# A change to a kernel

A Trainium2 kernel in raw Bass. Each change is traced through the code before it is run; then its result is given, and at the end why.

## The inputs

From the reference program:

~~~python
kernel_name = 'mk_early_fusion_d1_tok_img768_r4_0cab35'
~~~

The reference program's inputs, by name, type and shape:

~~~text
x: float32 [4, 3, 96, 96]
txt: float32 [4, 512, 192]
L0_tok_W: float32 [192, 768]
L0_tok_b: float32 [192]
L0_tok_class_token: float32 [1, 192]
L0_tok_pos_embedding: float32 [37, 192]
L0_attn_w_qkv: float32 [192, 576]
L0_attn_b_qkv: float32 [576]
L0_attn_w_out: float32 [192, 192]
L0_attn_b_out: float32 [192]
L0_attn_w_mem: float32 [192, 192]
L0_attn_b_mem: float32 [192]
L0_attn_memory: float32 [1, 64, 192]
L0_ffn_router_w: float32 [8, 192]
L0_ffn_w1: float32 [8, 192, 768]
L0_ffn_w2: float32 [8, 768, 192]
~~~

## The kernel

This version passes the check below. Parts that the changes do not touch are left out, as marked.

~~~python
from contextlib import ExitStack
import concourse.bass as bass
from concourse import mybir
from concourse.alu_op_type import AluOpType as ALU
F32 = mybir.dt.float32
BF16 = mybir.dt.bfloat16
U32 = mybir.dt.uint32
I32 = mybir.dt.int32
F32R = mybir.dt.float32r
ACT = mybir.ActivationFunctionType
AX = mybir.AxisListType.X
P = 128
B = 4
D = 192
DL = D - P
H, HD = 12, 16
NPATCH = 36
NIMG = NPATCH + 1
NTXT = 512
T = NIMG + NTXT
TT = 5
NT = B * TT
# ... lines 23 to 25 left out
GH = 4
G = H // GH
# ... lines 28 to 32 left out
QC = 183
NC = T // QC
VW = 32
NE, DFF, TOPK = 8, 768, 2
FC = DFF // P
SLOT_TILES = (B * T * TOPK + NE * (P - 1)) // P
EXP_TILES = (B * T + P - 1) // P
# ... lines 40 to 46 stand in the diff
R = 3
PB = 4
C_ID, C_TRI, C_ONE = 0, P, 2 * P
C_PREF = 3 * P
C_TAU = C_PREF + NE
C_K = C_TAU + SLOT_TILES
# ... lines 53 to 69 stand in the diff
        "rstd": 2.0, "ln2": 0.3, "ln2T": 0.3, "router": 0.4, "whi": 2.0, "wload": 0.5}
LAG = 0.21
MODE = 0.11
# ... lines 73 to 84 left out
def needs(s):
    kind, i = s[0], s[1]
    batch = G * NC * TT
# ... lines 88 to 114 left out
    if kind == "value":
        return [("exp", i)] + ([("keep", i // TT - 1)] if i % TT == 0 and i else [])
    if kind == "keep":
        b = i // (G * NC)
# ... lines 119 to 126 stand in the diff
    if kind == "ln2":
        return [("rstd", i // TT)]
    return [(before[kind], i)] if kind in before else []
class Clocks:
# ... lines 131 to 133 left out
        self.at = {("refined", 0): 0.0}
    def on(self, engine, cost, ready=0.0):
        self.now[engine] = max(self.now[engine], ready) + cost
        return self.now[engine]
    def ready(self, s):
        when = 0.0
        for k in needs(s):
            if k not in self.at:
                return None
            if not (s[0] == "score" and k[0] == "value"):
                when = max(when, self.at[k])
        return when
    def idle(self, s):
        when, i = self.ready(s), s[1]
# ... lines 148 to 155 left out
    def issue(self, s):
        kind, i, at, on = s[0], s[1], self.at, self.on
        when, end, done = self.ready(s), None, None
# ... lines 159 to 174 left out
        elif kind in ("ln1", "ln2"):
# ... lines 176 to 178 left out
        elif kind in ("xT", "attT", "ln2T"):
# ... lines 180 to 182 left out
        elif kind in ("qk", "v"):
# ... lines 184 to 213 left out
        elif kind == "rstd":
            at[s] = on("DVE", 0.9, on("ACT", 3.2, on("DVE", 0.25)))
# ... lines 216 to 224 stand in the diff
def plan():
    front = lambda b: [("ln1", b * TT), ("ln1", b * TT + 1), ("xT", b * TT)] + [s for t in range(TT + 1) for s in (
# ... lines 227 to 231 left out
    merge = lambda b: [s for t in range(TT + 2) for s in (
# ... lines 233 to 235 left out
    gate = lambda b: [("rstd", b)] + [s for t in range(TT + 2) for s in (
# ... lines 237 to 239 left out
    units, NG = TT * NC, B * G
    scores, values, images, maxes, rest, loads, weights = streams = [[] for _ in range(7)]
    def spread(stream, stages, start, end):
        cost = [WORK.get(s[0], 0.1) for s in stages]
        done = 0.0
        for s, c in zip(stages, cost):
            stream.append((start + (end - start) * (done + c / 2) / sum(cost), s))
            done += c
# ... lines 248 to 255 left out
    spread(images, [s for b in range(1, B) for s in [("img", b)] + [("moments", b * TT + t) for t in range(TT)]] +
           [("first", 1)], -20.0, -12.0)
# ... lines 258 to 262 left out
    for b in range(B):
        at = b * G * units
        if b + 1 < B:
            spread(rest, front(b + 1), at, at + units * (1 + PHASE) - LEAD)
# ... lines 267 to 278 stand in the diff
        due = min(x for x, _, _ in first)
        choice = [(clocks.idle(s) + PULL * (x - due), x, n, s) for x, n, s in first
                  if x <= due + AHEAD and clocks.idle(s) is not None]
        _, _, n, s = min(choice)
# ... lines 283 to 291 stand in the diff
        "maxT": "A", "norm": "D", "attT": "A", "proj": "D", "ln2T": "A", "router": "D", "rank": "DD"}
def ring_plan():
    place, drains, count = {}, [], {"A": 0, "D": 0}
    for s in [("mem",), ("img", 0), ("memT",)] + ORDER + [("rank",)]:
        for part, who in enumerate(JOBS.get(s[0], "")):
# ... lines 297 to 301 left out
def build(nc, a, out):
    ctx = ExitStack()
    sb = lambda name, shape, dt=F32: ctx.enter_context(nc.sbuf_tensor(name, shape, dt))
    sem = lambda name: ctx.enter_context(nc.semaphore(name))
    with ctx:
        cst = sb("cst", [P, C_N])
        ident, tri, ones = cst[:, C_ID:C_ID + P], cst[:, C_TRI:C_TRI + P], cst[:, C_ONE:C_ONE + P]
        identb = sb("identb", [P, P], BF16)
# ... lines 310 to 316 stand in the diff
        xl = ctx.enter_context(top("xl", [P, 2, 2 * P], F32R))
        yb = ctx.enter_context(top("yb", [P, 2, D]))
        hg = ctx.enter_context(top("hg", [P, 2, DFF]))
        hTh = ctx.enter_context(top("hTh", [P, 2, DFF], F32R))
        hTl = ctx.enter_context(top("hTl", [P, 2, DFF], F32R))
# ... lines 322 to 346 left out
        oh = sb("oh", [P, 2, NT, NE])
        w8 = sb("w8", [P, NT, NE])
        w8b = sb("w8b", [P, NT, NE])
        posn = sb("posn", [P, NT, NE])
        both = sb("both", [P, NT, NE])
        m12 = sb("m12", [P, 2, NT])
# ... lines 353 to 371 stand in the diff
        row1 = sb("row1", [P, SLOT_TILES])
# ... lines 373 to 379 stand in the diff
            for sl in range(2):
                qst.append(asb(f"qst{sl}", [P, H, T], BF16))
                kst.append(asb(f"kst{sl}", [P, H, KEYS], BF16))
                val.append(asb(f"val{sl}", [P, 6, H, VW]))
                if sl == 0:
                    qk = asb("qk", [P, 2, 2 * D])
# ... lines 386 to 403 stand in the diff
        ring = [rings[:, i, :] for i in range(R)]
        swap = nc.dram_tensor("parts_transposed", (B, 2 * D, 3, KEYS), BF16, kind="Internal").ap()
# ... lines 406 to 412 stand in the diff
        s_dr = {"A": sem("s_drain_act"), "D": sem("s_drain_dve")}
        s_chain = sem("s_chain")
        s_achain = sem("s_achain")
        s_const = sem("s_const")
        s_var, s_r0 = sem("s_var"), sem("s_r0")
        s_xn = sem("s_xn")
# ... lines 419 to 422 left out
        s_swap = sem("s_swap_stored")
        s_load = [sem(f"s_stacked_group{j}") for j in range(G)]
        s_neg = sem("s_neg")
        s_mrow = sem("s_mrow")
        s_moff = sem("s_moff")
        s_score, s_exp, s_value, s_keep = sem("s_score"), sem("s_exp"), sem("s_value"), sem("s_keep")
        s_att = sem("s_att")
        s_ln2 = sem("s_ln2")
        s_shift, s_p = sem("s_shift"), sem("s_p")
# ... lines 432 to 438 stand in the diff
        s_mx, s_mxT = sem("s_slot_xT_ps"), sem("s_slot_xT")
        s_h, s_g, s_hTp = sem("s_hidden"), sem("s_gelu"), sem("s_hiddenT_ps")
        s_hThi, s_hT = sem("s_hiddenT_high"), sem("s_hiddenT")
        s_y, s_ysum, s_ysb = sem("s_y"), sem("s_y_sum"), sem("s_y_sbuf")
        s_acc = sem("s_accumulated")
        W = DFF // 2
        N_CONST = 14
        def bank(key):
            return ring[PLACE[key] % R]
        def job_free(eng, key):
            k = PLACE[key] - R
            if k >= 0:
                who, n = DRAINS[k]
                eng.wait_ge(s_dr[who], n)
        def job_done(eng, key):
            eng.wait_ge(s_ring, PLACE[key] + 1)
# ... lines 455 to 460 stand in the diff
        @block.sync
        def _(sp):
            sp.dma_start(cst[:], a["cst"]).then_inc(ld_cst, 16)
            def load(dst, src, done):
                sp.dma_start(dst[0][:], a[src][0:P, :]).then_inc(done, 16)
                sp.dma_start(dst[1][:], a[src][P:P + dst[1].shape[0], :]).then_inc(done, 16)
# ... lines 467 to 485 left out
            for s in ORDER:
# ... lines 487 to 509 left out
                elif s[0] == "ln2":
# ... lines 511 to 514 left out
                    sp.wait_ge(s_ln2, i + 1)
                    sp.dma_start(out[r:r + n, :], h_all[0:n, i, :]).then_inc(s_hst, 16)
                    sp.dma_start(xrow[r:r + n, 0:D], xn[0:n, i, :]).then_inc(s_xst, 16)
# ... lines 518 to 533 stand in the diff
                (v[:], 0.0), (v[:, 0:TT - 1, :, HD:HD + 1], 1.0),
                (v[0:NIMG, TT - 1:TT, :, HD:HD + 1], 1.0), (v[MEM:P, TT:TT + 1, :, HD:HD + 1], 1.0))] + [
                     (xT[1][DL:DL + 1, :, :], 1.0), (qk[0:MEM, 0, 0:D], 0.0), (mv[:], 1.0), (mx[:], 0.0),
                     (mt[:], 0.0), (logit[:], 0.0)]
            for k, (dst, v) in enumerate(fills):
                pool.memset(dst, v).then_inc(s_const, 1)
                pool.wait_ge(s_const, k + 1)
            steps = [0]
            def link(ins):
# ... lines 543 to 548 stand in the diff
                    _, i, step = s
                    n = rows_of(i % TT)
                    high, middle, low = (qkp[0:n, i % 2, part, :] for part in range(3))
# ... lines 552 to 556 left out
                    else:
                        link(pool.tensor_copy(middle, rest[0:n, :]))
                        link(pool.tensor_tensor(low, rest[0:n, :], middle, ALU.subtract))
# ... lines 560 to 597 stand in the diff
                pool.wait_ge(s_ysb, i + 1)
                if i == 0:
                    pool.wait_ge(s_hst, 16 * (NT + 1))
# ... lines 601 to 607 left out
        def _(act):
# ... lines 609 to 642 left out
            for s in ORDER:
# ... lines 644 to 681 left out
                elif kind == "score":
                    n = s[1]
                    act.wait_ge(s_score, n + 1)
                    if n >= PB:
                        act.wait_ge(s_value, n - PB + 1)
                    act.activation(pr[:, n % PB], psS[:, n % 2, :, 0:2 * QC], ACT.Exp, scale=HD ** -0.5).then_inc(s_exp, 1)
                elif kind == "keep":
                    c = s[1]
                    g, q = divmod(c, NC)
                    b = g // G
# ... lines 692 to 698 stand in the diff
                    act.activation(w8b[:], w8[:], ACT.Exp).then_inc(s_p, 1)
# ... lines 700 to 721 stand in the diff
                act.wait_ge(s_h, i + 1)
                act.wait_ge(s_hTp, i - 1) if not isinstance(i, int) or i >= 2 else None
                act.activation(hg[:, cur, :].rearrange("p (a f) -> p a f", a=2), psS[:, cur, :, 0:W], ACT.Gelu_apprx_tanh).then_inc(s_g, 1)
            def high(i, cur):
                act.wait_ge(s_hTp, i + 1)
                act.wait_ge(s_y, i - 1) if not isinstance(i, int) or i >= 2 else None
                for half in range(2):
                    act.activation(hTh[:, cur, half * W:(half + 1) * W], ring[1 + half][:, 0:W], ACT.Copy).then_inc(s_hThi, 1)
            def result(i, cur):
                act.wait_ge(s_ysum, i + 1)
                act.wait_ge(s_acc, 16 * i - 16) if not isinstance(i, int) or i >= 2 else None
# ... lines 733 to 738 stand in the diff
                    gelu(i + 1, 1 - cur)
# ... lines 740 to 749 left out
        def _(pe):
# ... lines 751 to 784 left out
            for s in ORDER:
# ... lines 786 to 854 left out
                elif kind == "value":
# ... lines 856 to 873 left out
                    ins.then_inc(s_value, 1)
                elif kind == "norm":
                    l = s[2]
                    if t == 0:
                        pe.wait_ge(s_keep, (b + 1) * G * NC)
# ... lines 879 to 885 stand in the diff
                    job_free(pe, s + (0,))
                    transpose2(bank(s + (0,)), att[0:n, i % 2, :], n).then_inc(s_ring, 1)
                elif kind == "proj":
                    drained(pe, ("attT", i, 0))
                    job_free(pe, s + (0,))
                    group(bank(s + (0,))[0:n, 0:D], [(xT[k][:, i % 2, 0:n], wout[k][:]) for k in range(2)]).then_inc(s_ring, 1)
                elif kind == "ln2T":
                    pe.wait_ge(s_ln2, i + 1)
                    job_free(pe, s + (0,))
                    transpose2(bank(s + (0,)), xn[0:n, i, :], n).then_inc(s_ring, 1)
                elif kind == "router":
                    drained(pe, ("ln2T", i, 0))
                    job_free(pe, s + (0,))
# ... lines 899 to 913 stand in the diff
                return pe.value_load(tex[0:1, bass.ds(i, 1)], min_val=0, max_val=NE - 1)
            def slot_T(i, cur, pair, down_next=False):
                pe.wait_ge(s_mxT, 1) if isinstance(i, int) and i == 1 else None
                pe.wait_ge(s_x[cur], 16 * (pair + 1))
                pe.transpose(ring[0][:, 0:P], mx_in[:, cur, 0:P], ident)
                if down_next:
                    pe.wait_ge(s_hT, 2 * i - 3)
# ... lines 921 to 932 stand in the diff
                for c in range(FC):
                    ins = pe.transpose(ring[1 + c // 3][:, (c % 3) * P:(c % 3 + 1) * P], hg[:, cur, c * P:(c + 1) * P], ident)
                ins.then_inc(s_hTp, 1)
            def down(i, cur, e):
# ... lines 937 to 950 stand in the diff
            up(0, 0, load_expert(0))
# ... lines 952 to 957 stand in the diff
                    e, e2 = load_expert(i), load_expert(i + 2)
                    slot_T(i + 2, u, pair + 1, True)
# ... lines 960 to 969 left out
        def _(dve):
            steps = [0]
            def link(ins):
                steps[0] += 1
                ins.then_inc(s_chain, 1)
                dve.wait_ge(s_chain, steps[0])
# ... lines 976 to 1080 left out
                    dve.tensor_tensor(prod[0:n, l], src[:, :, :, 0:HD], r, ALU.mult).then_inc(s_dr["D"], 1)
# ... lines 1082 to 1091 left out
                    dve.tensor_tensor(h_all[0:n, i, :], bank(s + (0,))[0:n, 0:D], h_all[0:n, i, :], ALU.add).then_inc(s_dr["D"], 1)
# ... lines 1093 to 1102 left out
                    dve.tensor_copy(logit[0:n, i, :], bank(s + (0,))[0:n, 0:NE]).then_inc(s_dr["D"], 1)
            drained(dve, ("router", NT - 1, 0))
            wide = lambda x: x.rearrange("p (i o) -> p i o", o=1).to_broadcast([P, NT, NE])
            pref = cst[:, C_PREF:C_PREF + NE].rearrange("p (o e) -> p o e", o=1).to_broadcast([P, NT, NE])
            work = logit
            for c in range(2):
# ... lines 1109 to 1114 left out
                if c == 0:
                    link(dve.tensor_scalar(w8b[:], oh[:, 0], -3.0e38, None, ALU.mult))
# ... lines 1117 to 1202 stand in the diff
                dve.tensor_copy(xh[:, cur, :], ring[0][:, 0:2 * P]).then_inc(s_xh, 1)
                dve.wait_ge(s_xh, i + 1)
                dve.tensor_tensor(xl[:, cur, :], ring[0][:, 0:2 * P], xh[:, cur, :], ALU.subtract).then_inc(s_mxT, 1)
            def low(i, cur):
                for half in range(2):
                    cols = slice(half * W, (half + 1) * W)
# ... lines 1209 to 1211 left out
            def total(i, cur):
# ... lines 1213 to 1232 left out
def kernel(x, txt, L0_tok_W, L0_tok_b, L0_tok_class_token, L0_tok_pos_embedding, L0_attn_w_qkv, L0_attn_b_qkv,
# ... lines 1234 to 1243 left out
    patchT = np.zeros((PC, P, B, NIMG), x.dtype)
    patchT[:, :, :, 1:] = pt.reshape(PC, P, B, NPATCH)
# ... lines 1246 to 1255 stand in the diff
    cst[0, C_SEL] = 1
    cst[1, C_SEL + 1:C_SEL + NIMG] = 1
# ... lines 1258 to 1266 stand in the diff
    mem = f(L0_attn_memory)[0]
    arrays = {
# ... lines 1269 to 1284 left out
    ins, aps = {}, {}
# ... lines 1286 to 1293 left out
~~~

## The check

Each version is built for the chip and then run in the instruction-level simulator with its race detector on. The run must end, and the outputs must be finite and agree with the reference within bounds. A version can fail by a data race, a semaphore race, a deadlock, NaN or inf, wrong values, a read of memory that it has not written, or a refusal by the build. The simulator fills memory that was never written with NaN and refuses most reads of bytes that still belong to an earlier tile.

## Change 1, to the kernel above

~~~diff
--- before.py
+++ after.py
@@ -40,7 +40,8 @@
 EPS = 1e-5
 NROWS = B * T + P
 HOTS = 10
-SW = 1536
+STEP = 1.5 * P * 2.0 ** 23
+SW = 1152
 Q_PARTS, K_PARTS = (0, 0, 0, 1, 1, 2), (0, 1, 2, 0, 1, 0)
 QKC = 2 * D // P
 CHUNKS_OF = ((0, 2), (2, 3))
@@ -53,17 +54,18 @@
 C_VALID = C_K + EXP_TILES
 C_SEL = C_VALID + NT
 C_ROW = C_SEL + NIMG
-C_EMPTY = C_ROW + NT
+C_EMPTY = C_ROW + 2 * NT
 C_COL = C_EMPTY + 1
 C_N = C_COL + P
 def rows_of(t):
     return P if t < TT - 1 else NIMG
-def weight_chunks():
-    cuts = lambda n: [(c, min(SW, n - c)) for c in range(0, n, SW)]
-    return [(w, c, n) for w, total in (("w1a", NE * DFF), ("w1b", NE * DFF), ("w2", NE * FC * D))
-            for c, n in cuts(total)]
-CHUNKS = weight_chunks()
-EARLY = 4
+WEIGHTS = ("w1a", "w1b", "w2")
+CHUNKS = [(e, w) for e in range(NE) for w in WEIGHTS]
+A_HIGH, A_LOW, B_BOTH, W2 = 0, DFF, 2 * DFF, 3 * DFF
+EW = W2 + FC * 2 * D
+EARLY = 11
+BEFORE = 15
+EARLY_DFF = 3 * 3
 LEAD = 16
 PHASE = 0.42
 WORK = {"xT": 0.3, "qk": 1.3, "v": 0.7, "split": 0.75, "stack": 0.5, "max": 0.8, "norm": 0.8, "attT": 0.3, "proj": 1.4,
@@ -119,8 +121,10 @@
         return [("value", i * TT + TT - 1)] + ([("att", (b - 1) * TT - 1)] if b >= 2 else [])
     if kind == "norm":
         return [("keep", (i // TT + 1) * G * NC - 1)] + ([("turned", i - 2)] if i >= 2 and s[2] else [])
-    if kind == "whi" and i == 0:
-        return [("value", (B - 1) * batch - 1), ("load", B - 1, G - 1)]
+    if kind == "wload":
+        return [("value", (B - 1) * batch - 1), ("load", B - 1, G - 1)] + ([("att", (B - 1) * TT - 1)] if i >= EARLY_DFF else [])
+    if kind == "whi":
+        return [("landed", i // 3)]
     before = {"attT": "att", "proj": "attT", "ln2": "rstd", "ln2T": "ln2", "router": "ln2T"}
     if kind == "rstd":
         return [("proj", i * TT + TT - 1)]
@@ -216,9 +220,9 @@
         elif kind == "router":
             done = on("DVE", 0.2, end)
         elif kind == "whi":
-            on("ACT", 1.46)
+            on("ACT", (0.81, 1.62, 1.15)[i % 3], when)
         elif kind == "wload":
-            on("SP", 0.5)
+            at[("landed", i // 3)] = on("SP", 0.5, when) + 5.0
         if done is not None and span(s) is not None and kind not in ("score", "value"):
             self.free[slot] = done
         at.setdefault(s, when)
@@ -267,12 +271,10 @@
             loads += [(at + units * (1 + PHASE) - LEAD + 3.0 * j, ("load", b + 1, j)) for j in range(G)]
         if b > 0:
             spread(rest, merge(b - 1) + gate(b - 1), at + (units * (1 + PHASE) - LEAD if b + 1 < B else 0), at + G * units)
-    w = list(range(EARLY))
-    early = [("wload", k) for k in w[:2]]
-    for k in w:
-        early += [("whi", k)] + ([("wload", k + 2)] if k + 2 in w else [])
-    early += [("wload", EARLY), ("wload", EARLY + 1)]
-    spread(weights, early, (NG - G) * units + 1, NG * units)
+    early = [("wload", k) for k in range(EARLY_DFF)] + [("whi", k) for k in range(EARLY_DFF)]
+    spread(weights, early, (NG - G) * units + 1, (NG - 1) * units)
+    spread(weights, [("wload", k) for k in range(EARLY_DFF, EARLY + 1)] + [("whi", k) for k in range(EARLY_DFF, EARLY)],
+           (NG - 1) * units, NG * units - 4)
     order, clocks, head = [], Clocks(), [0] * len(streams)
     while any(h < len(x) for h, x in zip(head, streams)):
         first = [(x[h][0], n, x[h][1]) for n, (h, x) in enumerate(zip(head, streams)) if h < len(x)]
@@ -283,9 +285,8 @@
         clocks.issue(s)
         order.append(s)
         head[n] += 1
-    late = [[("whi", k)] + ([("wload", k + 2)] if k + 2 < len(CHUNKS) else []) for k in range(EARLY, len(CHUNKS))]
-    order += sum(late[0:2], []) + merge(B - 1) + sum(late[2:4], []) + gate(B - 1)
-    order += sum(late[4:5], []) + [("gates",)] + sum(late[5:], [])
+    order += merge(B - 1) + gate(B - 1) + [("gates",)] + [("wload", k) for k in range(EARLY + 1, len(CHUNKS))]
+    order += [("whi", k) for k in range(EARLY, len(CHUNKS))]
     return order
 ORDER = plan()
 JOBS = {"img": "D", "mem": "AA", "memT": "AA", "xT": "A", "qk": "A", "v": "A", "stack": "A", "max": "D",
@@ -310,7 +311,8 @@
         top = lambda name, shape, dt=F32: nc.sbuf_tensor(name, shape, dt, side="right")
         with top("rows", [P, 2, NT, D]) as rows:
             h_all, xn = rows[:, 0], rows[:, 1]
-        with top("hot", [P, 2, HOTS, P], F32R) as hot, top("sel", [P, 2, HOTS, 3, SLOT_TILES], F32R) as sel:
+        with (top("first_slots", [P, 3 * 2 * 2 * P]), top("hot", [P, 2 * NT, P], BF16) as hot,
+              top("at", [P, 2 * NT, SLOT_TILES], BF16) as at, top("sel", [P, 2, HOTS, 3, SLOT_TILES], BF16) as sel):
             pass
         mx_in = ctx.enter_context(top("mx_in", [P, 2, 2 * P]))
         xh = ctx.enter_context(top("xh", [P, 2, 2 * P], F32R))
@@ -353,19 +355,23 @@
         dd = sb("dd", [P, NT])
         gsum = sb("gsum", [P, NT])
         gw = sb("gw", [P, 2, NT])
-        pre = sb("pre", [P, 2, NT + 1, NE])
+        upto = sb("upto", [P, NE, NT])
+        keep = sb("keep", [P, NE, NT])
+        one8 = sb("one8", [P, NE])
+        colb = sb("colb", [P, P], BF16)
+        taub = sb("taub", [P, SLOT_TILES], BF16)
+        rowb = sb("rowb", [P, NT, 2], BF16)
+        picked = sb("picked", [P, 2, NT, NE])
         cmp = sb("cmp", [P, NE, EXP_TILES])
         nt_e = sb("nt_e", [P, NE])
-        end = sb("end", [P, 2, NE])
+        end = sb("end", [P, NE])
         base = sb("base", [P, NE])
         slotf = sb("slotf", [P, 2, NT])
-        slot = sb("slot", [P, 2, NT], I32)
-        within_i = sb("within_i", [P, 2, NT], I32)
-        tile_i = sb("tile_i", [P, 2, NT], I32)
-        within = sb("within", [P, 2, NT])
-        tile = sb("tile", [P, 2, NT])
-        weights = sb("weights", [P, 2, NT, 3], F32R)
-        at = sb("at", [P, HOTS, SLOT_TILES])
+        near = sb("near", [P, 2, NT])
+        within = sb("within", [P, 2, NT], BF16)
+        tile = sb("tile", [P, 2, NT], BF16)
+        gparts = sb("gparts", [P, 2, NT, 3], BF16)
+        grest = sb("grest", [P, 2, 2, NT])
         tcmp = sb("tcmp", [P, SLOT_TILES, NE])
         texf = sb("texf", [P, SLOT_TILES])
         tex = sb("tex", [P, SLOT_TILES], I32)
@@ -373,7 +379,7 @@
         rowf = sb("rowf", [P, SLOT_TILES])
         row = sb("row", [P, SLOT_TILES], U32)
         gate_of = sb("gate_of", [P, SLOT_TILES])
-        stage = sb("stage", [P, 2, SW])
+        stage = sb("stage", [P, 2, SW], F32R)
         with ExitStack() as attention:
             asb = lambda name, shape, dt=F32: attention.enter_context(nc.sbuf_tensor(name, shape, dt))
             qst, kst, val = [], [], []
@@ -386,18 +392,17 @@
                     qkp = asb("qk_parts", [P, 2, 3, 2 * D], BF16)
                     rest = asb("rest", [P, 2 * D])
                     partsT = asb("partsT", [P, QKC, 3, KEYS], BF16)
+                    oT = [asb("oT0", [P, G, 2, T])]
             mx = asb("mx", [P, 2, TT, GH])
             mt = asb("mt", [P, 2, TT, GH, 2])
             mp = asb("mp", [P, 2, TT, GH, 4], BF16)
             mrow = asb("mrow", [MROW + 8, T], BF16)
             pr = asb("pr", [P, PB, 2, 2 * QC])
-            oT = asb("oT", [P, 2, G, 2, T])
+            oT.append(asb("oT1", [P, G, 2, T]))
             rec = asb("rec", [P, 2, G, GH])
             prod = asb("prod", [P, 2, G, GH, HD])
             att = asb("att", [P, 2, D])
-        w1a = [sb("w1a_high", [P, NE * DFF], F32R), sb("w1a_low", [P, NE * DFF], F32R)]
-        w1b = sb("w1b", [P, NE * DFF], F32R)
-        w2 = sb("w2", [P, NE * FC, 2, D], F32R)
+        wts = sb("wts", [P, NE, EW], F32R)
         psS = ctx.enter_context(nc.psum_tensor("psS", [P, 2, 2, 512], F32))
         psO = ctx.enter_context(nc.psum_tensor("psO", [P, 512], F32))
         rings = ctx.enter_context(nc.psum_tensor("rings", [P, R, 512], F32))
@@ -406,7 +411,7 @@
         xrow = nc.dram_tensor("normalised", (NROWS, 2 * P), F32, kind="Internal").ap()
         ld_cst, ld_img, ld_first, ld_txt, ld_qkv, ld_mem, ld_out = (sem(n) for n in (
             "ld_cst", "ld_img", "ld_first_txt", "ld_txt", "ld_qkv", "ld_mem", "ld_out"))
-        ld_w = [sem("ld_weights_even"), sem("ld_weights_odd")]
+        ld_w = [sem(f"ld_weights{e}") for e in range(NE)]
         s_whi, s_wlo = sem("s_weights_high"), sem("s_weights_low")
         s_hst, s_xst = sem("s_residual_stored"), sem("s_normalised_stored")
         s_ring = sem("s_ring")
@@ -432,7 +437,7 @@
         s_hot = sem("s_hot")
         s_onehot = sem("s_onehot")
         s_list = sem("s_list")
-        s_route = sem("s_route")
+        s_route, s_gates = sem("s_route"), sem("s_gates")
         s_half = sem("s_y_half")
         s_xh = sem("s_slot_xT_high")
         s_x = [sem("s_slot_x_even"), sem("s_slot_x_odd")]
@@ -455,6 +460,12 @@
         def drained(eng, key):
             who, n = DRAINS[PLACE[key]]
             eng.wait_ge(s_dr[who], n)
+        def expert_part(k):
+            e, w = CHUNKS[k]
+            blocks = wts[:, e, W2:EW].rearrange("p (x l d) -> p x l d", l=2, d=D)
+            return {"w1a": (wts[:, e, A_HIGH:A_HIGH + DFF], wts[:, e, A_LOW:A_LOW + DFF]),
+                    "w1b": (wts[0:DL, e, B_BOTH:W2], wts[DL:P, e, B_BOTH:W2]),
+                    "w2": (blocks[:, :, 0, :], blocks[:, :, 1, :])}[w]
         def split_done(eng, i, step):
             eng.wait_ge(*((s_split, 2 * i + step + 1) if i < TT else (s_split_pool, 2 * (i - TT) + step + 1)))
         block = ctx.enter_context(nc.Block())
@@ -518,16 +529,26 @@
                     sp.dma_start(xrow[r:r + n, D:2 * P], xn[0:n, i, P:D]).then_inc(s_xst, 16)
                 elif s[0] == "wload":
                     k = s[1]
-                    w, c, n = CHUNKS[k]
-                    if k >= 2:
-                        sp.wait_ge(s_wlo, k - 1)
+                    e, w = CHUNKS[k]
+                    if k == 0:
+                        sp.wait_ge(s_value, (B - 1) * G * NC * TT)
+                        split_done(sp, NT - 1, 1)
+                        sp.wait_ge(s_swap, 16 * B)
+                    elif k == EARLY_DFF:
+                        sp.wait_ge(s_att, (B - 1) * TT)
+                    elif k == EARLY:
+                        sp.wait_ge(s_value, B * G * NC * TT)
+                    elif k == 3 * (NE - 2) + 2:
+                        job_done(sp, ("attT", NT - 1, 0))
+                    raw = expert_part(k)
                     if w == "w1b":
-                        for half in range(2):
-                            sp.dma_start(stage[half * DL:(half + 1) * DL, k % 2, 0:n],
-                                         a["w1"][P:D, c:c + n]).then_inc(ld_w[k % 2], 16)
+                        for dst in raw:
+                            sp.dma_start(dst.bitcast(F32), a["w1"][P:D, e * DFF:(e + 1) * DFF]).then_inc(ld_w[e], 16)
+                    elif w == "w1a":
+                        sp.dma_start(raw[1].bitcast(F32), a["w1"][0:P, e * DFF:(e + 1) * DFF]).then_inc(ld_w[e], 16)
                     else:
-                        src = a["w1"][0:P, c:c + n] if w == "w1a" else a["w2"][:, c:c + n]
-                        sp.dma_start(stage[:, k % 2, 0:n], src).then_inc(ld_w[k % 2], 16)
+                        sp.dma_start(raw[1].bitcast(F32), a["w2"][:, e * FC * D:(e + 1) * FC * D].rearrange(
+                            "p (x d) -> p x d", d=D)).then_inc(ld_w[e], 16)
         @block.gpsimd
         def _(pool):
             fills = [f for v in val for f in (
@@ -543,6 +564,18 @@
                 steps[0] += 1
                 ins.then_inc(s_pchain, 1)
                 pool.wait_ge(s_pchain, steps[0])
+            def low_part(k):
+                e, w = CHUNKS[k]
+                high, low = expert_part(k)
+                pool.wait_ge(s_whi, k + 1)
+                if w == "w1b":
+                    high = stage[DL:P, e % 2, 0:DFF]
+                for x in range(3):
+                    part = slice(x * DFF // 3, (x + 1) * DFF // 3) if w != "w2" else slice(x * FC // 3, (x + 1) * FC // 3)
+                    at_part = (slice(None), part) if w != "w2" else (slice(None), part, slice(None))
+                    ins = pool.tensor_tensor(low[at_part], low[at_part].bitcast(F32), high[at_part], ALU.subtract)
+                ins.then_inc(s_wlo, 1)
+                pool.wait_ge(s_wlo, k + 1)
             split_done(pool, TT - 1, 1)
             for s in ORDER:
                 if s[0] == "split" and s[1] >= TT:
@@ -560,38 +593,23 @@
                     pool.sem_inc(s_split_pool, 1)
                 elif s[0] == "whi":
                     k = s[1]
-                    w, c, n = CHUNKS[k]
-                    pool.wait_ge(s_whi, k + 1)
-                    if w == "w2":
-                        blocks = n // D
-                        cuts = [blocks * x // 3 for x in range(4)]
-                        for x0, x1 in zip(cuts, cuts[1:]):
-                            block = w2[:, c // D + x0:c // D + x1]
-                            ins = pool.tensor_tensor(block[:, :, 1, :],
-                                                     stage[:, k % 2, x0 * D:x1 * D].rearrange("p (x d) -> p x d", d=D),
-                                                     block[:, :, 0, :], ALU.subtract)
-                    else:
-                        for x in range(0, n, n // 3):
-                            cols = slice(c + x, c + x + n // 3)
-                            if w == "w1b":
-                                ins = pool.tensor_tensor(w1b[DL:P, cols], stage[DL:P, k % 2, x:x + n // 3], w1b[DL:P, cols],
-                                                         ALU.subtract)
-                            else:
-                                ins = pool.tensor_tensor(w1a[1][:, cols], stage[:, k % 2, x:x + n // 3], w1a[0][:, cols],
-                                                         ALU.subtract)
-                    ins.then_inc(s_wlo, 1)
-                    pool.wait_ge(s_wlo, k + 1)
+                    if k < BEFORE:
+                        low_part(k)
             def gather(i):
                 pool.indirect_dma_start(
                     out=mx_in[:, i % 2, :], out_offset=None, in_=xrow,
                     in_offset=bass.IndirectOffsetOnAxis(ap=row[:, i:i + 1], axis=0)).then_inc(s_x[i % 2], 16)
             pool.wait_ge(s_xst, 16 * (2 * NT + 1))
             pool.wait_ge(s_route, 1)
-            for i in range(4):
-                if i >= 2:
-                    pool.wait_ge(s_mx, i - 1)
+            for i in range(2):
                 gather(i)
+            for k in range(BEFORE, len(CHUNKS)):
+                low_part(k)
             for i in range(SLOT_TILES):
+                if i == 0:
+                    for x in (2, 3):
+                        pool.wait_ge(s_mx, x - 1)
+                        gather(x)
                 if i + 4 < SLOT_TILES:
                     pool.wait_ge(s_mx, i + 3)
                     gather(i + 4)
@@ -692,7 +710,7 @@
                     act.wait_ge(s_value, (c + 1) * TT)
                     if b >= 2:
                         act.wait_ge(s_att, (b - 1) * TT)
-                    act.activation(oT[:, b % 2, g % G, :, q * QC:(q + 1) * QC],
+                    act.activation(oT[b % 2][:, g % G, :, q * QC:(q + 1) * QC],
                                    psO[:, 0:2 * QC].rearrange("p (l q) -> p l q", l=2), ACT.Copy).then_inc(s_keep, 1)
                 elif kind == "gates":
                     act.wait_ge(s_shift, 2)
@@ -700,22 +718,17 @@
                     act.activation(gw[:, 1, :], dd[:], ACT.Exp).then_inc(s_p, 1)
                 elif kind == "whi":
                     k = s[1]
-                    w, c, n = CHUNKS[k]
-                    act.wait_ge(ld_w[k % 2], 16 * sum(2 if CHUNKS[x][0] == "w1b" else 1 for x in range(k % 2, k + 1, 2)))
-                    if k == 0:
-                        act.wait_ge(s_value, (B - 1) * G * NC * TT)
-                        split_done(act, NT - 1, 1)
-                        act.wait_ge(s_swap, 16 * B)
-                    elif k == EARLY:
-                        act.wait_ge(s_value, B * G * NC * TT)
-                    elif k == len(CHUNKS) - 2:
-                        job_done(act, ("attT", NT - 1, 0))
-                    if w == "w2":
-                        act.activation(w2[:, c // D:(c + n) // D, 0, :],
-                                       stage[:, k % 2, 0:n].rearrange("p (x d) -> p x d", d=D), ACT.Copy).then_inc(s_whi, 1)
+                    e, w = CHUNKS[k]
+                    high, low = expert_part(k)
+                    if w == "w1a":
+                        act.wait_ge(ld_w[e], 16 * 4)
+                    if w == "w1b":
+                        if e >= 2:
+                            act.wait_ge(s_wlo, 3 * (e - 2) + 2)
+                        act.activation(stage[DL:P, e % 2, 0:DFF], low.bitcast(F32), ACT.Copy)
+                        act.activation(high, high.bitcast(F32), ACT.Copy).then_inc(s_whi, 1)
                     else:
-                        dst = w1a[0] if w == "w1a" else w1b
-                        act.activation(dst[:, c:c + n], stage[:, k % 2, 0:n], ACT.Copy).then_inc(s_whi, 1)
+                        act.activation(high, low.bitcast(F32), ACT.Copy).then_inc(s_whi, 1)
                 elif kind == "rstd":
                     power(s[1] * TT, (s[1] + 1) * TT, s[1] + 3)
             def gelu(i, cur):
@@ -733,6 +746,8 @@
                 act.activation(yb[:, cur, :], ysum[:, cur, :], ACT.Copy, scale=gate_of[:, bass.ds(i, 1)]).then_inc(s_ysb, 1)
             def item(i, cur):
                 high(i, cur)
+                if isinstance(i, int) and i == 1:
+                    act.wait_ge(s_gates, 1)
                 if not isinstance(i, int) or i >= 1:
                     result(i - 1, 1 - cur)
                 if not isinstance(i, int) or i + 1 < SLOT_TILES:
@@ -879,7 +894,7 @@
                     job_free(pe, s + (0,))
                     for g in range(G):
                         ins = pe.transpose(bank(s + (0,))[0:n, g * P:(g + 1) * P],
-                                           oT[:, b % 2, g, l, t * P:t * P + n], ident)
+                                           oT[b % 2][:, g, l, t * P:t * P + n], ident)
                     ins.then_inc(s_ring, 1)
                 elif kind == "attT":
                     pe.wait_ge(s_att, i + 1)
@@ -899,15 +914,23 @@
                     group(bank(s + (0,))[0:n, 0:NE],
                           [(xT[0][:, i % 2, 0:n], wr[0][:]), (xT[1][0:DL, i % 2, 0:n], wr[1][:])]).then_inc(s_ring, 1)
             pe.wait_ge(s_hot, 1)
-            for c, m in enumerate((tri, ones)):
+            for c, (m, counted) in enumerate(((tri, both[:]), (ones, both[:].rearrange("p i e -> p e i")))):
                 job_free(pe, ("rank", c))
-                pe.matmul(bank(("rank", c))[:, 0:NT * NE], m, both[:].rearrange("p i e -> p (i e)"),
-                          start=True, stop=True).then_inc(s_ring, 1)
+                dst = bank(("rank", c))[:, 0:NT * NE].rearrange("p (x y) -> p x y", y=(NE, NT)[c])
+                pe.matmul(dst, m, counted, start=True, stop=True).then_inc(s_ring, 1)
             pe.wait_ge(s_keep, B * G * NC)
             for q in range(2 * NT // HOTS):
                 pe.wait_ge(s_onehot, q + 1)
                 for j in range(HOTS):
-                    ins = pe.matmul(psO[:, 0:3 * SLOT_TILES], hot[:, q % 2, j, :], sel[:, q % 2, j].rearrange("p c t -> p (c t)"),
+                    for x in range(2):
+                        ins = pe.matmul(psO[:, 0:SLOT_TILES], hot[:, q * HOTS + j, :], sel[:, q % 2, j, x, :],
+                                        start=(q + j + x == 0), stop=(q == 2 * NT // HOTS - 1 and j == HOTS - 1 and x == 1))
+                ins.then_inc(s_list, 1)
+            for q in range(2 * NT // HOTS):
+                pe.wait_ge(s_onehot, 2 * NT // HOTS + q + 1)
+                for j in range(HOTS):
+                    ins = pe.matmul(psO[:, SLOT_TILES:4 * SLOT_TILES], hot[:, q * HOTS + j, :],
+                                    sel[:, q % 2, j].rearrange("p c t -> p (c t)"),
                                     start=(q + j == 0), stop=(q == 2 * NT // HOTS - 1 and j == HOTS - 1))
                 ins.then_inc(s_list, 1)
             def load_expert(i):
@@ -921,12 +944,13 @@
                 pe.transpose(ring[0][:, P:2 * P], mx_in[:, cur, P:2 * P], ident).then_inc(s_mx, 1)
             def up(i, cur, e):
                 pe.wait_ge(s_mxT, i + 1)
+                pe.wait_ge(s_wlo, 3 * e + 3)
+                part = lambda off: wts[:, bass.ds(e, 1), off:off + W].rearrange("p o n -> p (o n)")
                 for half in range(2):
-                    cols = bass.ds(e * DFF + half * W, W)
+                    a_high, a_low, b_both = (part(x + half * W) for x in (A_HIGH, A_LOW, B_BOTH))
                     ins = group(psS[:, cur, half, 0:W],
-                                [(xh[:, cur, 0:P], w1a[0][:, cols]), (xl[:, cur, 0:P], w1a[0][:, cols]),
-                                 (xh[:, cur, 0:P], w1a[1][:, cols]),
-                                 (xh[:, cur, P:2 * P], w1b[:, cols]), (xl[:, cur, P:2 * P], w1b[:, cols])])
+                                [(xh[:, cur, 0:P], a_high), (xl[:, cur, 0:P], a_high), (xh[:, cur, 0:P], a_low),
+                                 (xh[:, cur, P:2 * P], b_both), (xl[:, cur, P:2 * P], b_both)])
                 ins.then_inc(s_h, 1)
             def hidden_T(i, cur):
                 pe.wait_ge(s_g, i + 1)
@@ -937,14 +961,13 @@
                 for c in range(FC):
                     if c == FC // 2:
                         pe.wait_ge(s_hT, 2 * i + 2)
-                    block, rows_c = bass.ds(e * FC + c, 1), slice(c * P, (c + 1) * P)
-                    wide = (psO[:, 0:2 * D], hTh[:, cur, rows_c], w2[:, block].rearrange("p x l d -> p (x l d)"))
-                    narrow = (psO[:, 0:D], hTl[:, cur, rows_c], w2[:, block, 0, :].rearrange("p x d -> p (x d)"))
+                    rows_c, w0 = slice(c * P, (c + 1) * P), W2 + c * 2 * D
+                    wide = (psO[:, 0:2 * D], hTh[:, cur, rows_c], wts[:, bass.ds(e, 1), w0:w0 + 2 * D].rearrange("p o n -> p (o n)"))
+                    narrow = (psO[:, 0:D], hTl[:, cur, rows_c], wts[:, bass.ds(e, 1), w0:w0 + D].rearrange("p o n -> p (o n)"))
                     for x in ((wide, narrow) if c == 0 else (narrow, wide)):
                         ins = pe.matmul(*x, start=(c == 0 and x is wide), stop=(c == FC - 1 and x is wide))
                 ins.then_inc(s_y, 1)
             pe.wait_ge(s_route, 1)
-            pe.wait_ge(s_wlo, len(CHUNKS))
             for c in range(2):
                 drained(pe, ("rank", c))
             slot_T(0, 0, 0)
@@ -952,6 +975,7 @@
             slot_T(1, 1, 0)
             hidden_T(0, 0)
             up(1, 1, load_expert(1))
+            pe.wait_ge(s_gates, 1)
             with pe.Fori(0, SLOT_TILES // 2 - 1) as pair:
                 for u in range(2):
                     i = 2 * pair + u
@@ -1117,86 +1141,85 @@
                     link(dve.tensor_tensor(posn[:], logit[:], w8b[:], ALU.add))
                     work = posn
             valid = cst[:, C_VALID:C_VALID + NT]
-            for c in range(2):
-                link(dve.tensor_tensor(oh[:, c], oh[:, c], wide(valid), ALU.mult))
+            pair = lambda x: x.rearrange("p (c i e) -> p c i e", c=1, e=NE).to_broadcast([P, 2, NT, NE])
+            link(dve.tensor_tensor(oh[:], oh[:], valid.rearrange("p (c i e) -> p c i e", c=1, e=1).to_broadcast([P, 2, NT, NE]), ALU.mult))
             dve.tensor_tensor(both[:], oh[:, 0], oh[:, 1], ALU.add).then_inc(s_hot, 1)
             dve.tensor_tensor(w8[:], logit[:], wide(m12[:, 0, :]), ALU.subtract).then_inc(s_shift, 1)
             dve.tensor_tensor(dd[:], m12[:, 1, :], m12[:, 0, :], ALU.subtract).then_inc(s_shift, 1)
+            dve.memset(one8[:], 1.0).then_inc(s_chain, 1)
+            steps[0] += 1
+            link(dve.memset(keep[:], 1.0))
+            dve.memset(keep[:, :, 0:1], 0.0).then_inc(s_chain, 1)
+            dve.tensor_copy(colb[:], cst[:, C_COL:C_COL + P]).then_inc(s_chain, 1)
+            dve.tensor_copy(taub[:], cst[:, C_TAU:C_TAU + SLOT_TILES]).then_inc(s_chain, 1)
+            steps[0] += 3
+            link(dve.tensor_copy(rowb[:].rearrange("p i w -> p (i w)"), cst[:, C_ROW:C_ROW + 2 * NT]))
             job_done(dve, ("rank", 0))
             job_done(dve, ("rank", 1))
             rank = bank(("rank", 0))[:, 0:NT * NE].rearrange("p (i e) -> p i e", e=NE)
-            total = bank(("rank", 1))[:, 0:NT * NE].rearrange("p (i e) -> p i e", e=NE)
-            link(dve.memset(pre[:, :, 0:1, :], 0.0))
-            link(dve.tensor_copy(pre[:, 0, 1:NT + 1, :], total))
-            cur, step = 0, 1
-            while step < NT:
-                dve.tensor_copy(pre[:, 1 - cur, 1:1 + step, :], pre[:, cur, 1:1 + step, :]).then_inc(s_chain, 1)
-                steps[0] += 1
-                link(dve.tensor_tensor(pre[:, 1 - cur, 1 + step:NT + 1, :], pre[:, cur, 1 + step:NT + 1, :],
-                                       pre[:, cur, 1:NT + 1 - step, :], ALU.add))
-                cur, step = 1 - cur, 2 * step
-            count = pre[:, cur, NT:NT + 1, :].rearrange("p o e -> p e o").to_broadcast([P, NE, EXP_TILES])
+            link(dve.tensor_tensor_scan(upto[:].rearrange("p e i -> p (e i)"), keep[:].rearrange("p e i -> p (e i)"),
+                                        bank(("rank", 1))[:, 0:NT * NE], 0.0, ALU.mult, ALU.add))
+            link(dve.tensor_tensor(posn[:], rank, upto[:].rearrange("p e i -> p i e"), ALU.add))
+            count = upto[:, :, NT - 1:NT].to_broadcast([P, NE, EXP_TILES])
             kk = cst[:, C_K:C_K + EXP_TILES].rearrange("p (o k) -> p o k", o=1).to_broadcast([P, NE, EXP_TILES])
             link(dve.tensor_tensor(cmp[:], count, kk, ALU.is_gt))
             link(dve.tensor_reduce(nt_e[:], cmp[:], AX, ALU.add))
-            link(dve.tensor_copy(end[:, 0, :], nt_e[:]))
-            u, step = 0, 1
-            while step < NE:
-                dve.tensor_copy(end[:, 1 - u, 0:step], end[:, u, 0:step]).then_inc(s_chain, 1)
+            link(dve.tensor_tensor_scan(end[:], one8[:], nt_e[:], 0.0, ALU.mult, ALU.add))
+            link(dve.tensor_tensor(base[:], end[:], nt_e[:], ALU.subtract))
+            link(dve.scalar_tensor_tensor(out=posn[:], in0=base[:].rearrange("p (o e) -> p o e", o=1).to_broadcast([P, NT, NE]),
+                                          scalar=float(P), in1=posn[:], op0=ALU.mult, op1=ALU.add))
+            link(dve.tensor_tensor(picked[:], oh[:], pair(posn[:].rearrange("p i e -> p (i e)")), ALU.mult))
+            link(dve.tensor_reduce(slotf[:], picked[:], AX, ALU.add))
+            link(dve.tensor_scalar(near[:], slotf[:], 0.5 - P / 2, STEP, ALU.add, ALU.add))
+            link(dve.tensor_scalar(tile[:], near[:], -STEP, None, ALU.add))
+            link(dve.scalar_tensor_tensor(out=within[:], in0=near[:], scalar=-STEP, in1=slotf[:], op0=ALU.add, op1=ALU.subtract))
+            dve.wait_ge(s_hst, 16 * (NT + 1))
+            dve.wait_ge(s_xst, 16 * (2 * NT + 1))
+            for q in range(2 * NT // HOTS):
+                c, i = divmod(q * HOTS, NT)
+                cols = slice(q * HOTS, (q + 1) * HOTS)
+                column = lambda x, n: x[:, c, i:i + HOTS].rearrange("p (j o) -> p j o", o=1).to_broadcast([P, HOTS, n])
+                along = lambda x, n: x[:].rearrange("p (o s) -> p o s", o=1).to_broadcast([P, HOTS, n])
+                dve.tensor_tensor(hot[:, cols], along(colb, P), column(within, P), ALU.is_equal).then_inc(s_chain, 1)
                 steps[0] += 1
-                link(dve.tensor_tensor(end[:, 1 - u, step:NE], end[:, u, step:NE], end[:, u, 0:NE - step], ALU.add))
-                u, step = 1 - u, 2 * step
-            link(dve.tensor_tensor(base[:], end[:, u, :], nt_e[:], ALU.subtract))
-            link(dve.tensor_scalar(base[:], base[:], float(P), None, ALU.mult))
-            link(dve.tensor_tensor(posn[:], rank, pre[:, cur, 0:NT, :], ALU.add))
-            link(dve.tensor_tensor(posn[:], posn[:], base[:].rearrange("p (o e) -> p o e", o=1).to_broadcast([P, NT, NE]), ALU.add))
-            for c in range(2):
-                link(dve.tensor_tensor(both[:], oh[:, c], posn[:], ALU.mult))
-                link(dve.tensor_reduce(slotf[:, c, :], both[:], AX, ALU.add))
-            link(dve.tensor_copy(slot[:], slotf[:]))
-            tau = cst[:, C_TAU:C_TAU + SLOT_TILES].rearrange("p (t o) -> p t o", o=1).to_broadcast([P, SLOT_TILES, NE])
-            ends = end[:, u, :].rearrange("p (o e) -> p o e", o=1).to_broadcast([P, SLOT_TILES, NE])
-            link(dve.tensor_tensor(tcmp[:], tau, ends, ALU.is_ge))
-            link(dve.tensor_reduce(texf[:], tcmp[:], AX, ALU.add))
-            link(dve.tensor_scalar(texf[:], texf[:], float(NE - 1), None, ALU.min))
-            link(dve.tensor_copy(tex[:], texf[:]))
-            dve.sem_inc(s_dr["D"], 2)
-            link(dve.tensor_scalar(within_i[:], slot[:], P - 1, None, ALU.bitwise_and))
-            link(dve.tensor_scalar(tile_i[:], slot[:], P.bit_length() - 1, None, ALU.logical_shift_right))
-            link(dve.tensor_copy(within[:], within_i[:]))
-            link(dve.tensor_copy(tile[:], tile_i[:]))
+                link(dve.tensor_tensor(at[:, cols], along(taub, SLOT_TILES), column(tile, SLOT_TILES), ALU.is_equal))
+                if q >= 2:
+                    dve.wait_ge(s_list, q - 1)
+                x = at[:, cols].rearrange("p j (o t) -> p j o t", o=1).to_broadcast([P, HOTS, 2, SLOT_TILES])
+                y = rowb[:, i:i + HOTS].rearrange("p j (w o) -> p j w o", o=1).to_broadcast([P, HOTS, 2, SLOT_TILES])
+                dve.tensor_tensor(sel[:, q % 2, :, 0:2], x, y, ALU.mult).then_inc(s_onehot, 1)
+            taus = cst[:, C_TAU:C_TAU + SLOT_TILES].rearrange("p (t o) -> p t o", o=1).to_broadcast([P, SLOT_TILES, NE])
+            link(dve.tensor_scalar(base[:], end[:], float(P), None, ALU.mult))
+            ends = base[:].rearrange("p (o e) -> p o e", o=1).to_broadcast([P, SLOT_TILES, NE])
             dve.wait_ge(s_p, 2)
             link(dve.tensor_reduce(gsum[:], w8b[:], AX, ALU.add))
             link(dve.reciprocal(gw[:, 0, :], gsum[:]))
             link(dve.tensor_tensor(gw[:, 1, :], gw[:, 1, :], gw[:, 0, :], ALU.mult))
-            for c in range(2):
-                weight = weights[:, c].rearrange("p i w -> p w i")
-                link(dve.tensor_tensor(gw[:, c, :], gw[:, c, :], valid, ALU.mult))
-                dve.tensor_copy(weight[:, 0, :], cst[:, C_ROW:C_ROW + NT])
-                link(dve.tensor_copy(weight[:, 1, :], gw[:, c, :]))
-                link(dve.tensor_tensor(weight[:, 2, :], gw[:, c, :], weight[:, 1, :], ALU.subtract))
-            dve.wait_ge(s_hst, 16 * (NT + 1))
-            dve.wait_ge(s_xst, 16 * (2 * NT + 1))
+            link(dve.tensor_tensor(gw[:], gw[:], valid.rearrange("p (c i) -> p c i", c=1).to_broadcast([P, 2, NT]), ALU.mult))
+            link(dve.tensor_copy(gparts[:, :, :, 0], gw[:]))
+            link(dve.tensor_tensor(grest[:, 0], gw[:], gparts[:, :, :, 0], ALU.subtract))
+            link(dve.tensor_copy(gparts[:, :, :, 1], grest[:, 0]))
+            link(dve.tensor_tensor(gparts[:, :, :, 2], grest[:, 0], gparts[:, :, :, 1], ALU.subtract))
+            dve.wait_ge(s_list, 2 * NT // HOTS)
+            link(dve.tensor_scalar(row1[:], psO[:, 0:SLOT_TILES], 0.0, cst[:, C_EMPTY:C_EMPTY + 1], ALU.is_equal, ALU.mult))
+            link(dve.scalar_tensor_tensor(out=rowf[:], in0=psO[:, 0:SLOT_TILES], scalar=-1.0, in1=row1[:], op0=ALU.add, op1=ALU.add))
+            dve.tensor_copy(row[:], rowf[:]).then_inc(s_route, 1)
+            link(dve.tensor_tensor(tcmp[:], taus, ends, ALU.is_ge))
+            link(dve.tensor_reduce(texf[:], tcmp[:], AX, ALU.add))
+            link(dve.tensor_scalar(texf[:], texf[:], float(NE - 1), None, ALU.min))
+            dve.tensor_copy(tex[:], texf[:]).then_inc(s_dr["D"], 2)
             for q in range(2 * NT // HOTS):
                 c, i = divmod(q * HOTS, NT)
-                if q >= 2:
-                    dve.wait_ge(s_list, q - 1)
-                column = lambda x, n: x[:, c, i:i + HOTS].rearrange("p (j o) -> p j o", o=1).to_broadcast([P, HOTS, n])
-                col = cst[:, C_COL:C_COL + P].rearrange("p (o s) -> p o s", o=1).to_broadcast([P, HOTS, P])
-                dve.tensor_tensor(hot[:, q % 2], col, column(within, P), ALU.is_equal)
-                taus = cst[:, C_TAU:C_TAU + SLOT_TILES].rearrange("p (o t) -> p o t", o=1).to_broadcast([P, HOTS, SLOT_TILES])
-                link(dve.tensor_tensor(at[:], taus, column(tile, SLOT_TILES), ALU.is_equal))
-                x = at[:].rearrange("p j (o t) -> p j o t", o=1).to_broadcast([P, HOTS, 3, SLOT_TILES])
-                y = weights[:, c, i:i + HOTS].rearrange("p j (w o) -> p j w o", o=1).to_broadcast([P, HOTS, 3, SLOT_TILES])
-                link(dve.tensor_tensor(sel[:, q % 2], x, y, ALU.mult))
-                dve.sem_inc(s_onehot, 1)
-            dve.wait_ge(s_list, 2 * NT // HOTS)
-            link(dve.tensor_copy(gate_of[:], psO[:, 2 * SLOT_TILES:3 * SLOT_TILES]))
-            link(dve.tensor_tensor(gate_of[:], psO[:, SLOT_TILES:2 * SLOT_TILES], gate_of[:], ALU.add))
-            link(dve.tensor_scalar(row1[:], psO[:, 0:SLOT_TILES], 0.0, cst[:, C_EMPTY:C_EMPTY + 1], ALU.is_equal, ALU.mult))
-            link(dve.scalar_tensor_tensor(out=rowf[:], in0=psO[:, 0:SLOT_TILES], scalar=-1.0, in1=row1[:], op0=ALU.add, op1=ALU.add))
-            link(dve.tensor_copy(row[:], rowf[:]))
-            dve.sem_inc(s_route, 1)
+                dve.wait_ge(s_list, 2 * NT // HOTS + q - 1) if q >= 2 else None
+                x = at[:, q * HOTS:(q + 1) * HOTS].rearrange("p j (o t) -> p j o t", o=1).to_broadcast([P, HOTS, 3, SLOT_TILES])
+                y = gparts[:, c, i:i + HOTS].rearrange("p j (w o) -> p j w o", o=1).to_broadcast([P, HOTS, 3, SLOT_TILES])
+                dve.tensor_tensor(sel[:, q % 2], x, y, ALU.mult).then_inc(s_onehot, 1)
+            dve.wait_ge(s_list, 2 * (2 * NT // HOTS))
+            gate_ps = lambda w: psO[:, (w + 1) * SLOT_TILES:(w + 2) * SLOT_TILES]
+            link(dve.tensor_copy(gate_of[:], gate_ps(2)))
+            for w in (1, 0):
+                link(dve.tensor_tensor(gate_of[:], gate_ps(w), gate_of[:], ALU.add))
+            dve.sem_inc(s_gates, 1)
             def slot_T(i, cur):
                 dve.wait_ge(s_mx, i + 1)
                 dve.wait_ge(s_h, i - 1) if not isinstance(i, int) or i >= 2 else None
@@ -1246,10 +1269,10 @@
     with_row = lambda w, row: np.concatenate([w, row.reshape(1, -1)], 0)
     cst = np.zeros((P, C_N), np.float32)
     cst[:, C_ID:C_ID + P] = np.eye(P)
-    cst[:, C_TRI:C_TRI + P] = np.triu(np.ones((P, P)), 1)
+    cst[:, C_TRI:C_TRI + P] = np.triu(np.ones((P, P)), 1) - 1
     cst[:, C_ONE:C_ONE + P] = 1
     cst[:, C_PREF:C_PREF + NE] = NE - np.arange(NE)
-    cst[:, C_TAU:C_TAU + SLOT_TILES] = np.arange(SLOT_TILES)
+    cst[:, C_TAU:C_TAU + SLOT_TILES] = P * np.arange(SLOT_TILES)
     cst[:, C_K:C_K + EXP_TILES] = P * np.arange(EXP_TILES)
     for i in range(NT):
         cst[0:rows_of(i % TT), C_VALID + i] = 1
@@ -1258,9 +1281,11 @@
     for i in range(NT):
         b, t = divmod(i, TT)
         r = np.arange(rows_of(t))
-        cst[r, C_ROW + i] = b * T + (NIMG + t * P if t < TT - 1 else 0) + r + 1
+        row = b * T + (NIMG + t * P if t < TT - 1 else 0) + r + 1
+        cst[r, C_ROW + 2 * i] = row // 256 * 256
+        cst[r, C_ROW + 2 * i + 1] = row % 256
     cst[:, C_EMPTY] = B * T + np.arange(P) + 1
-    cst[:, C_COL:C_COL + P] = np.arange(P)
+    cst[:, C_COL:C_COL + P] = -np.arange(P)
     koff = np.zeros((KM - KQ, KEYS), np.float32)
     koff[0:2, 0:KEYS - MEM] = 1
     koff[2:4, KEYS - MEM:KEYS] = 1
~~~

### Trace

1. The diff, in order.
   - Constants: `SW` 1152, `STEP`, `CHUNKS` = 24 (expert, weight) pairs, `EARLY` 11, `BEFORE` 15, `EARLY_DFF` 9.
   - `needs`/`issue`: `wload` and `whi` get new planner conditions, with a `landed` key.
   - `plan`: loads 0-8 with `whi` 0-8, then loads 9, 10, 11 with `whi` 9, 10. The rest follow `gates`.
   - Right side: `hot`, `at`, `sel` become BF16. Routing tensors are replaced, `stage` becomes F32R, `oT` splits in two, and `wts` [P, 8, EW] holds all weights.
   - Semaphores: one `ld_w[e]` per expert, plus `s_gates`.
   - SP: raw weights land directly in `wts`, with waits at k = 0, 9, 11, 20.
   - Pool: `low_part`, and 2 gathers before the last parts.
   - ACT: high parts, a copy of w1b's low half into `stage`, waits on `ld_w[e]`.
   - PE: rank matmuls, two list groups in `psO`, a per-expert wait in `up`.
   - DVE: scans, new slot arithmetic, row list first and gates second.
   - Host: `tri - 1`, scaled tau, row split by 256, negative columns.

2. Sizes. H = 12 and GH = 4 give G = 3. T = 37 + 512 = 549, so NC = 3. `units = TT * NC` = 15, NG = B*G = 12, and there are NG*units = 180 score and value units. SLOT_TILES = (4392 + 1016)//128 = 42.

3. Slot arithmetic. STEP has an ulp of 128. For slot 0, 0.5 - 64 = -63.5 rounds to 0; for slot 127, 63.5 rounds to 0; for slot 128, 64.5 rounds to 128. Adding -STEP gives `tile` = 0, 0, 128, matching `P * np.arange`. `within` = tile - slot = -(slot mod 128), matching `-np.arange(P)`. The largest tile, 128*41, has a 6-bit significand, exact in BF16. Row parts up to 17*256, and 0-255, are exact too. Values hold.

4. Rank. `np.triu(.,1) - 1` turns the count before a row into that count minus the tile total. `upto` is inclusive of the tile, because `keep` is 0 at i = 0 of each expert and 1 elsewhere. Their sum is the exclusive prefix, and the expert-major order comes from `rearrange("p i e -> p e i")` on the second matmul. `end` is inclusive and `base = end - nt_e`. This closes.

5. Does the second list group damage the first in `psO`? Its start clears written-bits for the bank, not data, as the Trainium skill's PSUM page says, and columns 0:42 have finished accumulating. Could PE write while DVE reads columns 0:42? PE waits `s_onehot` ≥ 4 + q + 1, and DVE makes that increment after its linked reads of those columns. `sel[:, 0]` is rewritten only after `s_list` ≥ 4, and `sel[:, 1]` follows the same wait. Later `down` calls follow `pe.wait_ge(s_gates, 1)`. No conflict is seen.

6. The w1b copy into `stage[DL:P, e % 2]` has no increment; the next activation increments `s_whi`. ScalarE's queue is strict FIFO by the skill, so the later completion covers the first. Reuse by e = 2 waits `s_wlo` ≥ 2, which is low part k = 1, the reader of that buffer. Operands lie on partitions 64-127 together. Pool writes `low` from `low` and `stage`, element for element.

7. Load counts. Expert e issues one w1a, two w1b and one w2 DMA, so 4*16 = 64 on `ld_w[e]`. ACT waits `act.wait_ge(ld_w[e], 16 * 4)` at the w1a part only. That needs all three of wload 3e, 3e+1 and 3e+2. Experts 0, 1, 2 need loads 0-8. SP's first wait is value 135 at k = 0, and `whi` 0 also has value 134 behind it in the planner through its load. Those close, since no early load waits on anything later than batch 2.

8. Expert 3. `whi` 9 is (3, "w1a") and waits `ld_w[3]` ≥ 64. The DMAs are wload 9 (16), wload 10 (32) and wload 11 (16). SP before wload 11: `elif k == EARLY: sp.wait_ge(s_value, B * G * NC * TT)` = 180. So only 48 can arrive until all 180 values are done.

9. Are the last values independent of ACT's `whi` 9? A value needs its `exp`: planner rule `("exp", i)`, and the score branch on ACT increments `s_exp`. ACT runs ORDER in sequence, so if `whi` 9 stands before the last `score` item, ACT waits on SP, SP waits on value 180, and PE waits on an exp that ACT has not reached.

10. Where does ORDER put `whi` 9? `spread(weights, ..., (NG - 1) * units, NG * units - 4)` runs from 165 to 176. Costs are 3*0.5 for loads and 2*2.0 for the high parts, total 5.5, so 2 units of position per unit of cost. wload 9, 10, 11 sit at 165.5, 166.5, 167.5; `whi` 9 at 165 + 2*2.5 = 170; `whi` 10 at 174. About ten score units remain after 170.

11. Can the planner push `whi` 9 past the last score? `needs` gives only `("landed", 3)`, set when a wload of expert 3 is issued as SP time plus 5.0. `needs(("wload", 11))` asks for value 134, the load and att 14, not value 179. So the planner does not know SP's wait of 180. Att 14 belongs to batch 2's merge, spread over 135 to 180 with the gate after it: about 16.5 of 23.5 work, ending near 166. Landing is then expected around 172, after which `whi` 9 has no idle cost. A delay beyond 180 would need AHEAD of about 9 or more and a late landing. AHEAD, PULL and the body of `idle` are left out, so exact placement is not provable, but the targets are well inside the stream.

12. Correction of a possible escape: the old code put the all-values wait on ACT at `k == EARLY`, whose `whi` came after all attention items. The new wait moved to SP's wload 11, which is in the early list, and the expert-wide 64 makes `whi` 9 depend on it. Nothing printed breaks that dependency.

13. Remaining places. `up` waits `s_wlo` ≥ 3e+3. Pool's parts 15-23 follow `s_route`, whose chain needs `gates`, placed before the late `whi`. For k = 22 ACT waits `s_wlo` ≥ 17, supplied after the route. No second cycle appears. `result` waits `s_gates` before `gate_of` is read. The SBUF total cannot be formed from printed lines.

14. The strongest finding is the cycle ACT `whi` 9 → `ld_w[3]` = 64 → wload 11 → `s_value` = 180 → the last `exp` on ACT. It does not depend on timing once ORDER is fixed. Routing numbers and buffer reuse look sound. The forecast is a deadlock near the end of attention, with doubt only over the hidden planner constants.

Verdict before the run: it deadlocks (chance of passing: 24 in 100).

### Result

The version deadlocked.

~~~text
DeadlockException: Deadlock detected!
simulate(): machine quiescent with 57 timeline(s) still parked — deadlock:
  core 0 I-2165: parked on SemWait { wait: SyncWait { sync_type: semaphore, id: 110, ant_name: Some("ld_weights3"), wait_mode: sem_ge_imm, wait_value: Some(64), wait_reg: None }, receive_overhead_ns: 8 }
  core 0 I-373: parked on SemWait { wait: SyncWait { sync_type: semaphore, id: 143, ant_name: Some("s_value"), wait_mode: sem_ge_imm, wait_value: Some(180), wait_reg: None }, receive_overhead_ns: 0 }
  core 0 I-6029: parked on SemWait { wait: SyncWait { sync_type: semaphore, id: 142, ant_name: Some("s_exp"), wait_mode: sem_ge_imm, wait_value: Some(164), wait_reg: None }, receive_overhead_ns: 29 }
[cut]
~~~

## Trying a fix

Steps 8 to 14 found it: `ld_weights3` 64 is ACT at `whi` 9, `s_value` 180 is SP at `wload` 11, `s_exp` 164 is PE. The repair needs w2 on its own semaphore, so that `whi` 9 counts only w1's three transfers.

~~~diff
--- before.py
+++ after.py
@@ -413,4 +413,5 @@
             "ld_cst", "ld_img", "ld_first_txt", "ld_txt", "ld_qkv", "ld_mem", "ld_out"))
         ld_w = [sem(f"ld_weights{e}") for e in range(NE)]
+        ld_w2 = [sem(f"ld_down_weights{e}") for e in range(NE)]
         s_whi, s_wlo = sem("s_weights_high"), sem("s_weights_low")
         s_hst, s_xst = sem("s_residual_stored"), sem("s_normalised_stored")
@@ -549,5 +550,5 @@
                     else:
                         sp.dma_start(raw[1].bitcast(F32), a["w2"][:, e * FC * D:(e + 1) * FC * D].rearrange(
-                            "p (x d) -> p x d", d=D)).then_inc(ld_w[e], 16)
+                            "p (x d) -> p x d", d=D)).then_inc(ld_w2[e], 16)
         @block.gpsimd
         def _(pool):
@@ -722,5 +723,7 @@
                     high, low = expert_part(k)
                     if w == "w1a":
-                        act.wait_ge(ld_w[e], 16 * 4)
+                        act.wait_ge(ld_w[e], 16 * 3)
+                    elif w == "w2":
+                        act.wait_ge(ld_w2[e], 16)
                     if w == "w1b":
                         if e >= 2:
~~~

Loads 9 and 10 wait only for `s_att` 15, so `whi` 9 and 10 can finish before the last scores; `whi` 11 stands after `gates`. Each wait counts every transfer on its semaphore, 48 and 16. Eight more semaphores should fit. The doubt is a second fault hidden in the routing, the overlapping weights or the register-held wait in `up`, none of which has run yet. Chance of passing: 70 in 100.

The patched version failed with a data race.

~~~text
RaceCondition: Serialization hazard (Pool instruction with Q7 core 4 reading SBUF partitions 64-79 then Pool instruction with Q7 core 0 reading SBUF partitions 64-79): the earlier instruction completes at semaphore $164 >= 16 and engine Pool has only waited for $164 >= 0 when the current instruction issues; two Q7 cores both reading, or both writing, the same 16 SBUF partitions at the same time can corrupt data and hang the Pool engine (seen on trn2 hardware). Make the Pool engine wait for the earlier instruction's completion before it issues the current one.
Earlier instruction:
[cut]
~~~

### A second try, on top of the first

The first cause held: the deadlock is gone and a fault it hid now shows. Counted from `s_exp` at 142 plus the eight added semaphores, `$164` is `s_x[0]`, so the earlier instruction is `gather(0)`; its text is cut. Its offsets `row[:, i:i + 1]` start at partition 0, so core 4 reads partitions 64-79. The change moved `gather(0)` and `gather(1)` ahead of the parts from `BEFORE`. Part 16 is (5, "w1b"), whose operands start at `DL` = 64, so core 0 reads 64-79. Pool waits there only for `s_whi`, and part 15's `s_wlo` orders no gather. Both gathers need a wait, 16 on each `s_x`, before the parts. Gathers 2 and 3 need none, since `low_part` ends on `s_wlo`.

~~~diff
--- before.py
+++ after.py
@@ -605,4 +605,6 @@
             for i in range(2):
                 gather(i)
+            for done in s_x:
+                pool.wait_ge(done, 16)
             for k in range(BEFORE, len(CHUNKS)):
                 low_part(k)
~~~

Both gathers are already issued and depend on nothing later, so the waits cannot close a cycle. Gathers 2 and 3 follow them on Pool, so a later increment cannot stand in for a counted one. No semaphore and no byte is added. The run stopped where the late parts meet the gathers, so the expert loop, the register-held `s_wlo` wait and the final values remain unproved. Chance of passing: 74 in 100.

The patched version passed the check.

The pass confirms that the ring is broken and the gather hazard ordered, though the patched version was not run on a chip. Both patches cure their faults; the passing run tested them together. The last one gives up the overlap of gathers 0 and 1 with part 15, whose operands start at partition 0; the waits could stand before part 16. SP items behind `wload` 11 still wait for the last values. Two sentences of the first try need a correction. Loads 9 and 10 wait for more than `s_att` 15, since they inherit the waits of the SP items ahead of them, load 0's among them. Part of the overlapping weights had already run, since ACT had passed `whi` 0 to 8 when it parked at `whi` 9.

## Why change 1 failed

An engine runs its queue in order, so a wait that counts a transfer inherits every wait ahead of that transfer on the issuing queue. Before the change, the wait for all values stood on ACT at `k == EARLY`, after every score. The same in-order waits would hang a chip.

The second rule is about Pool. Its cores are counted from an operand's start partition, and by the Trainium skill's GPSIMD page consecutive Pool instructions are no barrier between cores. So `gather(0)`, which starts at partition 0, and part 16, which starts at 64, read partitions 64-79 with different cores, and Pool must wait for the gather's completion before it issues the part. Before the change, every low part was waited for before the first gather.

The trace in hindsight. The forecast of a deadlock was right: steps 8 and 9 decided it. The trace missed the Pool hazard. Step 1 listed "2 gathers before the last parts" and step 6 placed the w1b operands on partitions 64-127, but no step set the two side by side.

Step 3, "Row parts up to 17*256": rows end at B*T = 2196, so the high part ends at 8*256 = 2048; still exact.

Step 7, "no early load waits on anything later than batch 2": load 0 runs `split_done(sp, NT - 1, 1)`, tile 19 of batch 3, and waits for `s_swap` 16*B.

Step 10, "About ten score units remain after 170": the parked `s_exp` 164 leaves at least 17, scores 163 to 179.

Steps 10 and 11 estimated placement over left-out lines (AHEAD, PULL, `idle`, the score stream); the first result settles that `whi` 9 came before the last score.

Step 12, "after all attention items": the old `whi` at `k == EARLY` came after all scores and values, but in `late[0:2]`, before `merge(B - 1)`.

To carry over. For each wait on DMA completions, sum what it counts, find the last DMA that it needs, and trace the waits that stand ahead of that DMA on the issuing queue. If one of them needs, directly or through other engines, work that follows the wait on the waiting engine, the kernel deadlocks. When Pool instructions are reordered, compare the start partitions of every two, adjacent or not, where Pool does not wait for the earlier one's completion before it issues the later. If the starts put different cores on the same 16 partitions, both reading or both writing, a wait that proves the earlier one complete, or an explicit drain, is needed; here part 15's `s_wlo` does not replace the wait for `gather(0)`.
